# A change to a kernel

A Trainium2 kernel in raw Bass. Each change is traced through the code before it is run; then its result is given, and at the end why.

## The inputs

From the reference program:

~~~python
kernel_name = 'mk_conv_preact_d4_conv_nhwc768_r4_ed9d26'
~~~

The reference program's inputs, by name, type and shape:

~~~text
x: float32 [2, 48, 48, 192]
L0_conv_registers: float32 [16, 192]
L0_conv_qkv_w: float32 [576, 192]
L0_conv_qkv_b: float32 [576]
L0_conv_out_w: float32 [192, 192]
L0_conv_out_b: float32 [192]
L1_conv_in_proj_w: float32 [192, 192]
L1_conv_conv_w: float32 [96, 1, 3, 3]
L1_conv_conv_b: float32 [96]
L1_conv_x_proj_w: float32 [4, 44, 96]
L1_conv_dt_projs_w: float32 [4, 96, 12]
L1_conv_dt_projs_b: float32 [4, 96]
L1_conv_A_logs: float32 [384, 16]
L1_conv_Ds: float32 [384]
L1_conv_out_norm_g: float32 [96]
L1_conv_out_norm_b: float32 [96]
L1_conv_out_proj_w: float32 [192, 96]
L2_conv_in_proj_w: float32 [192, 192]
L2_conv_conv_w: float32 [96, 1, 3, 3]
L2_conv_conv_b: float32 [96]
L2_conv_x_proj_w: float32 [4, 44, 96]
L2_conv_dt_projs_w: float32 [4, 96, 12]
L2_conv_dt_projs_b: float32 [4, 96]
L2_conv_A_logs: float32 [384, 16]
L2_conv_Ds: float32 [384]
L2_conv_out_norm_g: float32 [96]
L2_conv_out_norm_b: float32 [96]
L2_conv_out_proj_w: float32 [192, 96]
L3_conv_qkv_w: float32 [192, 576]
L3_conv_qkv_b: float32 [576]
L3_conv_proj_w: float32 [192, 192]
L3_conv_proj_b: float32 [192]
L3_conv_rel_pos_h: float32 [31, 16]
L3_conv_rel_pos_w: float32 [31, 16]
~~~

## The kernel

This version passes the check below. Parts that the changes do not touch are left out, as marked.

~~~python
from contextlib import ExitStack
import numpy as np
import concourse.bass as bass
from concourse import mybir
F32 = mybir.dt.float32
F16 = mybir.dt.float16
BF16 = mybir.dt.bfloat16
ALU = mybir.AluOpType
ACT = mybir.ActivationFunctionType
AX_X = mybir.AxisListType.X
B, H, W, C = 2, 48, 48, 192
L = H * W
# ... lines 13 to 19 left out
CH = 512
# ... lines 21 to 24 left out
WIN = 7
# ... lines 26 to 36 left out
DI, NS, DT_R, ND = 96, 16, 12, 4
# ... lines 38 to 44 left out
TAB = 2 * RK - 3
A_MOST, DT_LEAST = 2.0 ** 115, 2.0 ** -109
class Chain:
    def __init__(self, eng, sem, base=0):
        self.eng, self.sem, self.base, self.n = eng, sem, base, 0
# ... lines 50 to 53 left out
class Scope:
# ... lines 55 to 63 left out
    def sb(self, name, shape, dtype=F32):
        return self.stack.enter_context(self.nc.sbuf_tensor(f"{self.name}_{name}", shape, dtype))
    def ps(self, name, shape, dtype=F32):
        return self.stack.enter_context(self.nc.psum_tensor(f"{self.name}_{name}", shape, dtype))
    def sem(self, name):
        self.sems.append(self.nc.alloc_semaphore(f"{self.name}_{name}"))
        return self.sems[-1]
    def block(self):
        return self.nc.Block()
def group_norm(nc, name, X, XN, group_mean, load=None, preload=None, stats=None):
    with Scope(nc, name) as s:
# ... lines 75 to 80 left out
        spread = s.sb("spread", [CP, CC * B])
# ... lines 82 to 86 left out
        loaded = [s.sem(f"loaded{i}") for i in range(CC * B)]
        channel_ready, gm_ready, spread_ready, gv_ready = (
            s.sem(n) for n in ("channel", "gm", "spread", "gv"))
# ... lines 90 to 92 left out
        with s.block() as block:
            if load is not None or preload is not None:
                @block.sync
                def _(sp):
                    if load is not None:
                        load(sp, loaded)
# ... lines 99 to 101 left out
            def _(dve):
                link = Chain(dve, own)
                for n, (c, b) in enumerate(parts):
                    if made:
                        break
                    if load is not None:
                        dve.wait_ge(loaded[n], 16)
                    for k, (at, w) in enumerate(STRIPS):
                        last = dve.bn_stats(stats[:, n, k, :], X[:, c, b * L + at:b * L + at + w])
                if not made:
                    link(last)
                for n in range(len(parts)):
                    last = dve.bn_aggr(mv[:, n, :], stats[:, n, :, :].rearrange("p k s -> p (k s)"))
                last.then_inc(channel_ready, 1)
# ... lines 116 to 119 left out
                link(dve.tensor_tensor(spread[:], dev[:], dev[:], ALU.mult))
                link(dve.tensor_tensor(spread[:], spread[:], mv[:, :, 1], ALU.add))
# ... lines 122 to 126 left out
                dve.scalar_tensor_tensor(shift[:], gmean[:], -1.0, rstd[:], ALU.mult, ALU.mult)\
                   .then_inc(affine_ready, 1)
                dve.wait_ge(affine_ready, 1)
                for n, (c, b) in enumerate(parts):
                    if n % 2:
                        dve.tensor_scalar(XN[:, c, b * L:(b + 1) * L], X[:, c, b * L:(b + 1) * L],
                                          rstd[:, n:n + 1], shift[:, n:n + 1], ALU.mult, ALU.add)\
# ... lines 134 to 136 left out
            def _(pe):
# ... lines 138 to 143 left out
                pe.matmul(gv_ps[:, 0:CC * B], group_mean[:, :], spread[:], start=True, stop=True)\
# ... lines 145 to 177 left out
def load_pair(sp, Q, K, parts, h, sems):
    buf = h % len(Q)
    for tile, halves, order, wide in ((Q, parts[0], (0, 0, 1), L), (K, parts[1], (0, 1, 0), LK)):
        for j, part in enumerate(order):
            src = halves[part][h * 2 * HD:(h + 1) * 2 * HD, 0:wide].rearrange("(e d) l -> d e l", e=2)
            sp.dma_start(tile[buf][j * HD:(j + 1) * HD, :, :], src).then_inc(sems[buf], 16)
def l0_front(nc, name, XN, t, w_sb, b_sb, bias, r_sb, loaded, n_loads, VT, parts, Q, K, VC, RV, v_dram, vr_dram,
# ... lines 185 to 188 left out
    with Scope(nc, name) as s:
# ... lines 190 to 201 left out
        def spread(main, fill):
# ... lines 203 to 207 left out
        jobs = (spread(product(0) + product(1), values[0:TILES] + [("v", TOK // 128, NREG)])
                + spread([x for r in range(2, len(rows)) for x in product(r)], values[TILES:]))
        J = len(jobs)
        def counts(kind):
            out, n = [], 0
            for x in jobs:
                n += x[0] == kind
                out.append(n)
# ... lines 216 to 235 left out
        with s.block() as block:
# ... lines 237 to 286 left out
            def _(pe):
                pe.wait_ge(loaded, n_loads)
# ... lines 289 to 306 left out
            def _(act):
                for n, x in enumerate(jobs):
                    if x[0] == "qk":
                        act.wait_ge(valued, nth_qk[n])
                        buffer_free(act, n)
                        act.activation(home(n, hi), raw(n), ACT.Copy).then_inc(rounded, 1)
            @block.vector
            def _(dve):
                dve.wait_ge(loaded, n_loads)
                def front(n):
# ... lines 317 to 326 left out
                    dve.tensor_scalar(value(n), acc[n % NB][0:CP, 0:w], b_sb[:, q * CC + c:q * CC + c + 1],
                                      QUARTER if q else 1.0, ALU.add, ALU.mult).then_inc(valued, 1)
# ... lines 329 to 340 left out
def layer0_attention(nc, t, X, stats, parts_dram, Q, K, VC, RV, v_dram, v_loaded, rv_loaded, loaded, consts, eye, o_dram, sum_dram, inv_dram):
# ... lines 342 to 350 left out
    NP, NS_PS, NR = 12, 3, 2
# ... lines 352 to 356 left out
    with Scope(nc, "l0a") as s:
        VH = [s.sb(f"vh{i}", [128, NPT, 4, VO]) for i in range(4)]
        ones = s.sb("ones", [128, NPT, 4])
        P = s.sb("p", [128, NP, 4, PQ])
# ... lines 361 to 365 left out
        SPREAD = s.sb("spread", [128, QPH, PQ])
# ... lines 367 to 378 left out
        scored, exped, summed, o_taken, mx_made, mx_taken = (
            s.sem(n) for n in ("scored", "exped", "summed", "o_taken", "mx_made", "mx_taken"))
# ... lines 381 to 393 left out
        for h in range(NPAIR + 1):
            for pos, what in enumerate(ring):
# ... lines 396 to 403 left out
                at_unit.setdefault(max(slot, -1), []).append(len(passes))
                passes.append((h, what))
# ... lines 406 to 414 left out
        PPO = HPC // 2
        def load_operand(sp, b, c):
            last = (b * CC + c + 1) * PPO
            sp.wait_ge(out_stored, last * STORES)
# ... lines 419 to 425 left out
        with s.block() as block:
            @block.sync
            def _(sp):
# ... lines 429 to 442 left out
                def normalise(h):
# ... lines 444 to 457 left out
                    for g in range(4):
                        sp.dma_start(SPREAD[32 * g:32 * g + HD, :, :].rearrange("p q l -> p (q l)"),
                                     inv_dram[h:h + 1, g * SPAN:(g + 1) * SPAN].to_broadcast([HD, SPAN]))\
# ... lines 461 to 468 left out
                for h in range(NPAIR):
                    if h >= 1:
                        if 3 <= h + 2 < NPAIR:
                            sp.wait_ge(scored, h * IPH)
                            load_pair(sp, Q, K, parts_dram, h + 2, loaded)
# ... lines 474 to 485 left out
            def _(pool):
# ... lines 487 to 490 left out
                def copy_values(h):
# ... lines 492 to 495 left out
                    vc, rv = VC[g % 2], RV[:, g % (NH // VG), :].unsqueeze(1)
# ... lines 497 to 503 left out
                    for home, cols in heads:
                        pool.tensor_copy(home[0:32, NPW:NPT, 0, :], rv[0:32, :, cols].to_broadcast([32, NPT - NPW, HD]))\
                            .then_inc(v_copied, 1)
                        pool.tensor_copy(home[64:96, 0:NPW, 3, :], rv[64:96, :, cols].to_broadcast([32, NPW, HD]))\
# ... lines 508 to 511 left out
                def divide(h):
                    pool.wait_ge(inv_spread, (h + 1) * STORES)
                    since(pool, out_stored, h * STORES)
                    for r in range(3):
# ... lines 516 to 519 left out
                        pool.tensor_tensor(home, raw, inv, ALU.mult).then_inc(divided, 1)
# ... lines 521 to 529 left out
            def _(pe):
                pe.wait_ge(consts, 16 * 4 * NB)
                pe.wait_ge(cleared, NS_PS + 1)
                def mx_pass(n):
# ... lines 534 to 540 left out
                    if what[1] == 0:
                        pe.wait_ge(loaded[h % NB], LOADS * (h // NB + 1))
# ... lines 543 to 550 left out
                def scores(u):
# ... lines 552 to 554 left out
                    since(pe, exped, u + 1 - NS_PS)
# ... lines 556 to 559 left out
                    places.append((*regs_place(p), slice(L, LK)))
# ... lines 561 to 564 left out
                def values(n):
                    pe.wait_ge(exped, 4 * n + 4)
# ... lines 567 to 569 left out
                    for blk in range(4):
                        for g in range(4):
                            u = 4 * n + g
                            h, e, p = item(u)
                            mm = pe.matmul(o_ps[32 * g:32 * g + VO, 0:PQ], VH[h % 2 * 2 + e][:, p, blk, :],
                                           P[:, u % NP, blk, :], start=blk == 0, stop=blk == 3)
# ... lines 576 to 578 left out
                for u in range(NU):
                    scores(u)
                    for n in at_unit.get(u, []):
# ... lines 582 to 598 left out
            def _(dve):
# ... lines 600 to 602 left out
                def mx_take(n):
                    h, what = passes[n]
                    dve.wait_ge(mx_made, n + 1)
                    if what[0] == "turn":
                        since(dve, shift_loaded, 16 * (h - 1))
                        dve.tensor_scalar(M16[:], mx_ps[n % NR][0:IPH, 0, 0:PQ], -1.0 / SHIFT, None, ALU.mult)\
# ... lines 609 to 625 left out
                for u in range(NU):
                    if u % 4 == TAKE_AT and u >= 4:
                        take_quad(u // 4 - 1)
                    for n in at_unit.get(u, []):
# ... lines 630 to 655 left out
            def _(act):
                for u in range(NU):
                    act.wait_ge(scored, u + 1)
                    since(act, summed, u // 4 - NP // 4 + 1)
                    act.activation(P[:, u % NP, :, :], s_ps[u % NS_PS][:, :, :], ACT.Exp).then_inc(exped, 1)
def ssm_conv(nc, name, XN, late, U, UT, z_dram, u_dram, eye):
    PADW = W + 2
    STRIP = PH * W
    with Scope(nc, name) as s:
        w_sb, cw, cb, loaded = late.cw_in, late.cw, late.cb, late.conv_loaded
# ... lines 666 to 690 left out
        with s.block() as block:
# ... lines 692 to 703 left out
            def _(pe):
                pe.wait_ge(loaded, 48)
# ... lines 706 to 732 left out
            def _(pool):
# ... lines 734 to 737 left out
                pool.wait_ge(loaded, 48)
                for k in range(9):
                    pool.tensor_scalar(diag[:, k, :], eye[0:DI, 0:DI], cw[:, k:k + 1], None, ALU.mult)\
                        .then_inc(diag_made, 1)
            @block.scalar
            def _(act):
                def place(n):
                    b, r = strips[n]
                    act.wait_ge(x_ready, n + 1)
                    act.activation(pad[:, b, 1 + r:1 + r + PH, 1:1 + W],
                                   x_ps[n % 3][:, 0:STRIP].rearrange("p (h w) -> p h w", w=W), ACT.Copy)\
                       .then_inc(placed, 1)
# ... lines 750 to 768 left out
                for n in range(n_s):
                    if n in unit_after:
                        gate_unit(unit_after[n])
                    place(n)
# ... lines 773 to 783 left out
            def _(dve):
                link = Chain(dve, own)
                dve.wait_ge(loaded, 48)
                dve.wait_ge(padded, 4)
                for b, r in DVE_UNITS:
                    dve.wait_ge(placed, placed_for(b, r + UNIT))
                    c = conv[:, b, r * PADW:(r + UNIT) * PADW - 2]
                    for k in range(9):
                        at = (b * (H + 2) + r + k // 3) * PADW + k % 3
                        src = flat[:, at:at + UNIT * PADW - 2]
                        if k == 0:
                            link(dve.tensor_scalar(c, src, cw[:, 0:1], cb[:, 0:1], ALU.mult, ALU.add))
                        else:
                            link(dve.scalar_tensor_tensor(c, src, cw[:, k:k + 1], c, ALU.mult, ALU.add))
                    dve.sem_inc(tapped, 1)
def ssm_prepare(nc, name, t, pre, U, UT, dt_dram, du_dram, bc_dram, late):
# ... lines 800 to 802 left out
    NP = 4
    with Scope(nc, name) as s:
        wx = s.sb("wx", [DI, ND, 2 * NS])
# ... lines 806 to 811 left out
        x_ps = [s.ps(f"x{i}", [128, 2, CH]) for i in range(NP)]
        loaded, folded, placed, made, taken = (
            s.sem(n) for n in ("loaded", "folded", "placed", "made", "taken"))
# ... lines 815 to 823 left out
        with s.block() as block:
            @block.sync
            def _(sp):
                sp.dma_start(wx[:], t[pre + "xw_bc"].rearrange("k p n -> p k n")).then_inc(loaded, 16)
                sp.dma_start(wxdt[:], t[pre + "xw_dt"].rearrange("k p n -> p k n")).then_inc(loaded, 16)
                sp.dma_start(wdt[:], t[pre + "dtwT"].rearrange("k p n -> p k n")).then_inc(loaded, 16)
                sp.dma_start(bias[:], t[pre + "dtb"]).then_inc(loaded, 16)
                for n in range(UNITS):
# ... lines 832 to 838 left out
                    sp.dma_start(du_dram[n], D[:, i, :]).then_inc(du_stored[i], 16)
# ... lines 840 to 843 left out
            def _(pe):
                pe.wait_ge(loaded, 64)
# ... lines 846 to 850 left out
                for n in range(UNITS):
                    _, k = unit(n)
                    for j, (at, w) in enumerate(WIDE):
                        m = n * NW + j
                        if m >= NP:
                            pe.wait_ge(taken, 2 * (m - NP + 1))
                        for y in range(0, w, CH):
                            mm = pe.matmul(x_ps[m % NP][:, y // CH, 0:min(CH, w - y)], weights[:, k, :],
# ... lines 859 to 861 left out
            def _(act):
# ... lines 863 to 865 left out
                act.activation(weights[:, :, 0:DI], x_ps[0][0:DI, 0, 0:ND * DI].rearrange("p (k n) -> p k n", n=DI),
                               ACT.Copy).then_inc(placed, 1)
                act.wait_ge(placed, 2)
                for n in range(UNITS):
# ... lines 870 to 875 left out
                    for j, (at, w) in enumerate(WIDE):
                        m = n * NW + j
                        act.wait_ge(made, m + 1)
                        bank = x_ps[m % NP][:, 0, 0:w] if w <= CH else x_ps[m % NP][:]
                        dt, bc = T[0:DI, i, at:at + w], T[DI:128, i, at:at + w]
                        if w > CH:
                            dt, bc = (x.rearrange("p (y w) -> p y w", w=CH) for x in (dt, bc))
                        act.activation(dt, bank[0:DI], ACT.Softplus, bias=bias[:, k:k + 1]).then_inc(taken, 1)
                        act.activation(bc, bank[DI:128], ACT.Copy).then_inc(taken, 1)
            @block.vector
            def _(dve):
                late.make(dve)
                dve.wait_ge(loaded, 64)
                dve.tensor_copy(weights[:, :, DI:128], wx[:]).then_inc(placed, 1)
                for n in range(UNITS):
                    i = n % 2
                    dt = T[0:DI, i, :]
                    dve.wait_ge(taken, (n + 1) * NW * 2)
                    dve.tensor_scalar(dt, dt, DT_LEAST, None, ALU.max).then_inc(floored, 1)
                    dve.wait_ge(floored, n + 1)
                    if n >= 2:
                        dve.wait_ge(du_stored[i], 16 * (n // 2))
                    dve.tensor_tensor(D[:, i, :], dt, source(n), ALU.mult).then_inc(du_done, 1)
                dve.wait_ge(du_done, UNITS)
class LateConstants:
    def __init__(self, nc, s, t, pre, eye, ones_mean):
        self.t, self.pre, self.eye, self.ones_mean = t, pre, eye, ones_mean
        self.PICK = s.sb("pick", [128, 4, 128])
        self.SUM = s.sb("sum", [128, 4, 32])
        self.A = s.sb("a", [128, ND * 12])
        self.w_sb = s.sb("w", [DI, C])
        self.g = s.sb("g", [DI, 1])
        self.bb = s.sb("b", [DI, 1])
        self.eps = s.sb("eps", [DI, 1])
        self.Dk = s.sb("dk", [DI, ND])
        self.dsum = s.sb("dsum", [DI, 1])
        self.centre = s.sb("centre", [DI, DI])
        self.centre_skip = s.sb("centre_skip", [DI, DI])
        self.cw_in = s.sb("cw_in", [CP, CC, 2 * DI])
        self.cw = s.sb("cw", [DI, 9])
        self.cb = s.sb("cb", [DI, 1])
        self.conv_loaded, self.u_stored = s.sem("conv_loaded"), s.sem("u_stored")
        self.loaded, self.a_capped, self.a_exped, self.a_turned, self.centre_made = (
            s.sem(n) for n in ("loaded", "a_capped", "a_exped", "a_turned", "centre_made"))
    def load(self, sp):
        t, pre = self.t, self.pre
        sp.dma_start(self.cw_in[:], t[pre + "in_wT"].rearrange("(k p) n -> p k n", p=CP)).then_inc(self.conv_loaded, 16)
        sp.dma_start(self.cw[:], t[pre + "conv_w"]).then_inc(self.conv_loaded, 16)
        sp.dma_start(self.cb[:], t[pre + "conv_b"]).then_inc(self.conv_loaded, 16)
        for dst, src in ((self.A, t[pre + "A"]), (self.Dk, t[pre + "D"]), (self.g, t[pre + "norm_g"]),
                         (self.bb, t[pre + "norm_b"]), (self.w_sb, t[pre + "owT"]), (self.PICK, t["pick"]),
                         (self.SUM, t["state_sum"])):
            sp.dma_start(dst[:], src).then_inc(self.loaded, 16)
    def make(self, dve):
        dve.wait_ge(self.loaded, 16 * 7)
        dve.tensor_scalar(self.A[:], self.A[:], 88.0, None, ALU.min).then_inc(self.a_capped, 1)
        dve.memset(self.eps[:], 1e-5).then_inc(self.centre_made, 1)
        dve.tensor_tensor(self.centre[:], self.eye[0:DI, 0:DI], self.ones_mean[:], ALU.subtract)\
           .then_inc(self.centre_made, 1)
        dve.tensor_reduce(self.dsum[:], self.Dk[:], AX_X, ALU.add).then_inc(self.centre_made, 1)
        dve.wait_ge(self.centre_made, 3)
        dve.tensor_scalar(self.centre_skip[:], self.centre[:], self.dsum[:, 0:1], None, ALU.mult)\
           .then_inc(self.centre_made, 1)
        dve.wait_ge(self.a_exped, 1)
        dve.tensor_scalar(self.A[:], self.A[:], A_MOST, -1.0, ALU.min, ALU.mult).then_inc(self.a_turned, 1)
        dve.wait_ge(self.centre_made, 4)
        dve.wait_ge(self.a_turned, 1)
class GateInputs:
    def __init__(self, nc, s):
        self.U0, self.Z0, self.Y0, self.YT0 = (s.sb(n, [DI, L]) for n in ("u0", "z0", "y0", "yt0"))
        self.YS = s.sb("ys", [DI, 2, 768])
        self.u_loaded, self.y_loaded = s.sem("u_loaded"), s.sem("y_loaded")
        self.y_stored = [s.sem(f"y_stored{i}") for i in range(2)]
def ssm_scan(nc, name, t, pre, late, gate, eye, dt_dram, du_dram, bc_dram, u_dram, z_dram, y_dram):
    NG, NT = 4, 3
    NN = NG * NT
    TC = 768
    NC = L // TC
    PASSES = 2 * B * 2
    CHUNKS = PASSES * NC
    STEPS = CHUNKS * NN
    TRIPLES = STEPS // NT
# ... lines 958 to 963 stand in the diff
    with Scope(nc, name) as s:
        PICK, SUM, A, YS, y_stored = late.PICK, late.SUM, late.A, gate.YS, gate.y_stored
        DTU = [s.sb(f"dtu{i}", [128, NT, HALF]) for i in range(2)]
# ... lines 967 to 974 stand in the diff
        da_ps = [s.ps(f"da{i}", [128, 2 * CH]) for i in range(2)]
        du_ps = s.ps("dup", [128, 2 * CH])
# ... lines 977 to 991 stand in the diff
            p, cc = divmod(k, NC)
            d = p % 2
            return k, p, d, (NC - 1 - cc if d else cc), n
        def span(c):
            return slice(c * TC, (c + 1) * TC)
        def halves(dram, p, c, h):
            at = c * TC + h * HALF
            return dram[p, :, at:at + HALF].rearrange("(t e) l -> e t l", t=NT)
        def way(ap, d):
            return ap[:, ::-1] if d else ap
        def nth_y(k):
            p, cc = divmod(k, NC)
            return p // 2 * NC + cc
        def dve_steps_before(st):
            return st // NT * (NT - 1) + st % NT
        with s.block() as block:
            @block.sync
            def _(sp):
                def load_first():
                    for h in range(2):
                        sp.dma_start(DTU[0][64 + 32 * h:96 + 32 * h, :, :], halves(du_dram, 0, 0, h))\
# ... lines 1013 to 1025 stand in the diff
                              .then_inc(loaded[i], 16)
                    if k >= 2:
                        sp.wait_ge(weighted, (k - 1) * NN)
                        sp.wait_ge(pool_multiplied, (k - 1) * NG)
                        sp.wait_ge(multiplied, (k - 1) * NG * (NT - 1))
                    for j, dst in enumerate((REPB, REPC)):
                        sp.dma_start(dst[i][:], bc_dram[2 * p + j, :, span(c)].unsqueeze(0).to_broadcast([8, NS, TC]))\
                          .then_inc(rep_loaded[i], 16)
                def store_y(k):
                    _, p, d, c, _ = place(k * NN)
                    sp.wait_ge(y_taken, k + 1)
# ... lines 1037 to 1044 stand in the diff
                        store_y(k)
                    if k == 2:
                        sp.dma_start(gate.U0[:], u_dram[0]).then_inc(gate.u_loaded, 16)
                    if k == 6:
                        sp.dma_start(gate.Z0[:], z_dram[0]).then_inc(gate.u_loaded, 16)
                    if k == CHUNKS // 2:
                        for x in y_stored:
                            sp.wait_ge(x, 16 * CHUNKS // 8)
                        sp.dma_start(gate.Y0[:], y_dram[1]).then_inc(gate.y_loaded, 16)
                    if k == CHUNKS // 2 + 2:
                        sp.dma_start(gate.YT0[:], y_dram[2]).then_inc(gate.y_loaded, 16)
            @block.tensor
            def _(pe):
                def restore(st, row, out, done):
                    k, p, d, c, n = place(st)
                    g, tl = divmod(n, NT)
                    for h in range(2):
                        rows = slice(row + 32 * h, row + 32 * h + 32)
                        at = MID.start + h * HALF
                        mm = pe.matmul(out[:, at:at + HALF], PICK[rows, g, :], DTU[k % 2][rows, tl, :],
                                       start=True, stop=True)
                    mm.then_inc(done, 1)
                def restore_du(st):
                    k = st // NN
# ... lines 1069 to 1079 stand in the diff
                    g = n // NT
                    cols = slice(k * PIECE, (k + 1) * PIECE)
                    if k == 0:
                        pe.wait_ge(weighted, tr * NT + NT)
                        if g == 0:
                            pe.wait_ge(y_taken, tr // NG)
                    for tl in range(NT):
                        mm = pe.matmul(y_ps[32 * tl:32 * tl + 32, cols], SUM[:, g, :],
                                       SC[:, (tr * NT + tl) % NSC, cols], start=g == 0 and k != 1,
                                       stop=g == NG - 1 and d == 0 and k != 0)
                    if d == 1 and g == NG - 1:
                        for tl in range(NT):
# ... lines 1092 to 1106 stand in the diff
            def _(act):
                for h in range(2):
                    act.dma_start(DTU[0][32 * h:32 * h + 32, :, :], halves(dt_dram, 0, 0, h)).then_inc(loaded[0], 16)
                act.dma_start(REPC[0][:], bc_dram[1, :, span(0)].unsqueeze(0).to_broadcast([8, NS, TC]))\
                   .then_inc(rep_loaded[0], 16)
                def take_y(k):
                    _, p, d, c, _ = place(k * NN)
                    act.wait_ge(piece_summed, (k + 1) * NN)
                    if d == 1 and nth_y(k) >= 2:
# ... lines 1116 to 1132 stand in the diff
                                   scale=A[:, column:column + 1]).then_inc(exped, 1)
                    if st >= NN + LAG - 1 and (st - LAG + 1) % NN == 0:
                        take_y((st - LAG + 1) // NN - 1)
                take_y(CHUNKS - 1)
            @block.vector
            def _(dve):
                def weigh_inputs(st):
                    k, p, d, c, n = place(st)
                    m = dve_steps_before(st)
                    dve.wait_ge(rep_loaded[k % 2], (k // 2 + 1) * 32)
                    if m >= 3:
                        used = m - 3
                        dve.wait_ge(scanned, used // (NT - 1) * NT + used % (NT - 1) + 1)
                    dve.wait_ge(du_made, nth_du[st] + 1)
                    dve.tensor_tensor(BU[:, m % 3, :], du_ps[:, MID], REPB[k % 2][:], ALU.mult).then_inc(multiplied, 1)
                weigh_inputs(0)
                for st in range(STEPS):
                    k, p, d, c, n = place(st)
                    if st + 1 < STEPS and (st + 1) % NT != GP:
# ... lines 1152 to 1158 stand in the diff
                    dve.wait_ge(exped, st + 1)
                    if st >= NN:
                        dve.wait_ge(weighted, st - NN + 1)
                    chained = st // NN % NC
                    if chained:
                        dve.wait_ge(scanned, st - NN + 1)
                    edge = 0 if d else TC - 1
                    dve.tensor_tensor_scan(way(S[:, n, :], d), way(da_ps[st % 2][:, MID], d), way(bu, d),
                                           S[:, n, edge:edge + 1] if chained else 0.0, ALU.mult, ALU.add)\
                       .then_inc(scanned, 1)
            @block.gpsimd
            def _(pool):
                def weigh_inputs(st):
# ... lines 1172 to 1181 stand in the diff
                    k, p, d, c, n = place(st)
                    pool.wait_ge(scanned, st + 1)
                    if st >= NSC:
                        pool.wait_ge(piece_summed, ((st - NSC) // NT + 1) * NT)
                    pool.tensor_tensor(SC[:, st % NSC, :], S[:, n, :], REPC[k % 2][:], ALU.mult).then_inc(weighted, 1)
                    if st % NT == 0 and st + NT + GP < STEPS:
                        weigh_inputs(st + NT + GP)
def ssm_gate(nc, name, late, gate_in, ones_mean, X, stats, u_dram, z_dram, y_dram):
    STRIP = PH * W
    LAG = 2
    NA, NV, NO = 3, 2, 3
    with Scope(nc, name) as s:
        y = [gate_in.Y0, s.sb("y1", [DI, L])]
        yt = [gate_in.YT0, s.sb("yt1", [DI, L])]
        U = [gate_in.U0, s.sb("u1", [DI, L])]
        Z = [gate_in.Z0, s.sb("z1", [DI, L])]
        yc = [s.sb(f"yc{b}", [DI, L]) for b in range(B)]
        YG = [s.sb(f"yg{b}", [DI, L]) for b in range(B)]
        w_sb, g, bb, eps = late.w_sb, late.g, late.bb, late.eps
        centre, centre_skip = late.centre, late.centre_skip
        acc = [s.ps(f"acc{i}", [DI, CH]) for i in range(NA)]
        var_ps = [s.ps(f"var{i}", [DI, CH]) for i in range(NV)]
        out_ps = [s.ps(f"out{i}", [CP, CH]) for i in range(NO)]
        u_loaded, y_loaded, z_loaded = s.sem("u_loaded"), s.sem("y_loaded"), s.sem("z_loaded")
        joined, centred, kept, squared, varied, logged, rooted, scaled, done = (
            s.sem(n) for n in ("joined", "centred", "kept", "squared", "varied", "logged", "rooted", "scaled", "done"))
        projected, added, counted = (s.sem(n) for n in ("projected", "added", "counted"))
        jobs = [(b, r * W) for b in range(B) for r in range(0, H, PH)]
        NJ = len(jobs)
        PER = NJ // B
        pieces = [(n, m) for n in range(NJ) for m in range(CC)]
        def piece(buf, n):
            b, at = jobs[n]
            return buf[b][:, at:at + STRIP]
        def home(i):
            n, m = pieces[i]
            b, at = jobs[n]
            return X[:, m, b * L + at:b * L + at + STRIP]
        with s.block() as block:
            @block.sync
            def _(sp):
                sp.dma_start(U[1][:], u_dram[1]).then_inc(u_loaded, 16)
                for x in gate_in.y_stored:
                    sp.wait_ge(x, 16 * 3 * B)
                sp.dma_start(y[1][:], y_dram[3]).then_inc(y_loaded, 16)
                sp.dma_start(yt[1][:], y_dram[4]).then_inc(y_loaded, 16)
                sp.dma_start(Z[1][:], z_dram[1]).then_inc(z_loaded, 16)
            @block.gpsimd
            def _(pool):
                for n in range(NJ):
                    b, at = jobs[n]
                    if n == 0:
                        pool.wait_ge(gate_in.y_loaded, 32)
                    if n == PER:
                        pool.wait_ge(y_loaded, 32)
                    turned = yt[b][:].rearrange("p (w h) -> p h w", h=H)[:, at // W:at // W + PH, :]
                    mine = piece(y, n).rearrange("p (h w) -> p h w", w=W)
                    pool.tensor_tensor(mine, mine, turned, ALU.add).then_inc(joined, 1)
            @block.tensor
            def _(pe):
                pe.wait_ge(gate_in.u_loaded, 32)
                def centres(n):
                    if n == PER:
                        pe.wait_ge(u_loaded, 16)
                    if n >= NA:
                        pe.wait_ge(kept, n - NA + 1)
                    out = acc[n % NA][:, 0:STRIP]
                    pe.matmul(out, centre_skip[:], piece(U, n), start=True, stop=False)
                    pe.wait_ge(joined, n + 1)
                    pe.matmul(out, centre[:], piece(y, n), start=False, stop=True).then_inc(centred, 1)
                def variance(n):
                    pe.wait_ge(squared, n + 1)
                    if n >= NV:
                        pe.wait_ge(logged, n - NV + 1)
                    pe.matmul(var_ps[n % NV][:, 0:STRIP], ones_mean[:], piece(y, n), start=True, stop=True)\
                      .then_inc(varied, 1)
                def project(n):
                    pe.wait_ge(done, n + 1)
                    for m in range(CC):
                        i = n * CC + m
# ... lines 1262 to 1293 left out
            def _(dve):
# ... lines 1295 to 1298 left out
                def scale(n):
                    dve.wait_ge(rooted, n + 1)
                    dve.wait_ge(kept, n + 1)
                    dve.scalar_tensor_tensor(piece(yc, n), piece(yc, n), g[:, 0:1], piece(y, n), ALU.mult, ALU.mult)\
                       .then_inc(scaled, 1)
                def gate(n):
# ... lines 1305 to 1307 left out
                    dve.scalar_tensor_tensor(piece(YG, n), piece(yc, n), bb[:, 0:1], piece(Z, n), ALU.add, ALU.mult)\
# ... lines 1309 to 1331 left out
                last = CC * (NJ - 1)
                count(last - 2)
                count(last - 1)
                add(last)
                add(last + 1)
                count(last)
                count(last + 1)
                dve.wait_ge(counted, len(pieces))
def l3_front(nc, name, XN, t, w_sb, b_sb, bias, table, last, loaded, n_loads, V, homes, qx_dram, hx_dram):
# ... lines 1341 to 1343 left out
    with Scope(nc, name) as s:
# ... lines 1345 to 1359 left out
        def spread(main, fill):
# ... lines 1361 to 1366 left out
        jobs = (product(0, 0) + spread(terms(0), product(1, 0) + product(1, 1) + values[:FILL])
                + product(0, 1) + spread(terms(1), values[FILL:]))
        J = len(jobs)
        def counts(kinds):
            out, n = [], 0
            for x in jobs:
                n += x[0] in kinds
                out.append(n)
# ... lines 1375 to 1415 left out
        with s.block() as block:
# ... lines 1417 to 1449 left out
            def _(pe):
                pe.wait_ge(loaded, n_loads)
# ... lines 1452 to 1478 left out
            def _(act):
                act.wait_ge(cleared, 4 * B)
                for n, x in enumerate(jobs):
# ... lines 1482 to 1484 left out
                    if x[0] == "qk":
                        act.wait_ge(valued, nth_qk[n])
                        act.activation(qk_home(n, hi), value(n), ACT.Copy).then_inc(rounded, 1)
                    else:
                        act.wait_ge(ready, n + 1)
                        act.activation(rel_home(n, rhi), banked(n), ACT.Copy).then_inc(rounded, 1)
            @block.vector
            def _(dve):
                dve.wait_ge(loaded, n_loads)
                dve.tensor_tensor(table[:], table[:], last[:], ALU.subtract).then_inc(relative, 1)
                dve.wait_ge(cleared, 4 * B)
                def front(n):
# ... lines 1497 to 1505 left out
                    dve.tensor_scalar(value(n), acc[n % NB][0:CP, 0:w], b_sb[:, q * CC + c:q * CC + c + 1],
                                      QUARTER if q else 1.0, ALU.add, ALU.mult).then_inc(valued, 1)
# ... lines 1508 to 1523 left out
def layer3_attention(nc, t, X, out, qx_dram, kx_dram, hx_dram, V, eye, o_dram, sum_dram, inv_dram):
# ... lines 1525 to 1539 left out
    NR, NS_PS, NP = 2, 3, 6
# ... lines 1541 to 1546 left out
    with Scope(nc, "l3a") as s:
# ... lines 1548 to 1550 left out
        P = s.sb("p", [128, NP, HALF])
# ... lines 1552 to 1557 left out
        SPREAD = s.sb("spread", [128, NHALF, QG])
# ... lines 1559 to 1566 left out
        loaded = [s.sem(f"loaded{i}") for i in range(NB)]
# ... lines 1568 to 1572 left out
        scored, exped, summed, o_taken, mx_made, mx_taken, m_made = (
            s.sem(n) for n in ("scored", "exped", "summed", "o_taken", "mx_made", "mx_taken", "m_made"))
# ... lines 1575 to 1587 left out
        def place(unit, what):
            at_unit.setdefault(max(unit, -1), []).append(len(passes))
            passes.append(what)
        for m in range(BH * NMX + TURN_LATER + 1):
# ... lines 1592 to 1595 left out
            if h >= 0 and lag == TURN_LATER:
                turn_of[h] = len(passes)
                place(unit, ("turn", h))
            if m < BH * NMX:
                place(unit, ("mx", m))
# ... lines 1601 to 1606 left out
        def load_keys(sp, head):
            sp.dma_start(K[head % NB][0:3 * HD, :], kx_dram[head, :, :]).then_inc(loaded[head % NB], 16)
        def load_rows(sp, head):
            sp.dma_start(Q[head % NB][QROWS:QROWS + 16, :, :],
                         hx_dram[head, :, :, :].rearrange("(v r) p l -> (r p) v l", v=VAR))\
              .then_inc(loaded[head % NB], 16)
        def load_queries(sp, head, v):
            sp.dma_start(Q[head % NB][0:QROWS, v, :], qx_dram[head, :, :]).then_inc(loaded[head % NB], 16)
# ... lines 1615 to 1628 left out
        def store_inverses(sp, h):
# ... lines 1630 to 1632 left out
            for g in range(4):
                sp.dma_start(SPREAD[32 * g:32 * g + HD, :, :],
                             by_group(inv_dram[h:h + 1, :], g).to_broadcast([HD, NHALF, QG])).then_inc(inv_spread, 16)
# ... lines 1636 to 1654 left out
        with s.block() as block:
# ... lines 1656 to 1704 left out
            def _(pool):
# ... lines 1706 to 1714 left out
                def divide(h):
                    pool.wait_ge(inv_spread, (h + 1) * STORES)
                    since(pool, out_stored, h * STORES)
                    pool.tensor_tensor(NORM[:], OUT[:, h % 2, :, :], SPREAD[:], ALU.mult).then_inc(divided, 1)
# ... lines 1719 to 1726 left out
            def _(pe):
                pe.wait_ge(cleared, 2 * NB + 3)
                def mx_pass(n):
# ... lines 1730 to 1737 left out
                    if x == 0:
                        pe.wait_ge(loaded[h % NB], (h // NB + 1) * LOADS)
# ... lines 1740 to 1748 left out
                def score(u):
# ... lines 1750 to 1755 left out
                    since(pe, exped, u + 1 - NS_PS)
# ... lines 1757 to 1761 left out
                def values(k):
                    h, half, kt = k // KPH, k // KT, k % KT
                    pe.wait_ge(exped, (k + 1) * THIRDS)
# ... lines 1765 to 1768 left out
                    for g in range(4):
                        mm = pe.matmul(o_ps[32 * g:32 * g + 32, 0:QG], VH[h % NB][:, kt, :],
                                       P[:, k % NP, g * QG:(g + 1) * QG], start=kt == 0, stop=kt == KT - 1)
# ... lines 1772 to 1774 left out
                for u in range(NU):
                    score(u)
                    for n in at_unit.get(u, []):
# ... lines 1778 to 1793 left out
            def _(act):
                def take_out(half):
# ... lines 1796 to 1798 left out
                    act.activation(OUT[:, h % 2, half % NHALF, :], o_ps[:, 0:QG], ACT.Copy).then_inc(o_taken, 1)
                act.wait_ge(cleared, 2 * NB + 3)
                for u in range(NU):
                    k, third = divmod(u, THIRDS)
                    act.wait_ge(scored, u + 1)
                    if third == 0:
                        since(act, summed, k - NP + 1)
                    act.activation(P[:, k % NP, third * SW:(third + 1) * SW], s_ps[u % NS_PS][:, 0:SW], ACT.Exp)\
                       .then_inc(exped, 1)
# ... lines 1808 to 1812 left out
            def _(dve):
# ... lines 1814 to 1820 left out
                def mx_take(n):
# ... lines 1822 to 1826 left out
                    if what == "turn":
                        if i >= 1:
                            dve.wait_ge(shift_loaded[(i - 1) % NB], ((i - 1) // NB + 1) * SHIFTS)
                        dve.tensor_scalar(M16[:], mx_ps[n % NR][0:KT, 0, 0:128], -1.0, None, ALU.mult).then_inc(mx_taken, 1)
# ... lines 1831 to 1836 left out
                for u in range(NU):
                    for n in at_unit.get(u, []):
# ... lines 1839 to 1854 left out
def build(nc, t, out):
    with ExitStack() as outer:
        g = Scope(nc, "g")
        outer.enter_context(g)
        X = g.sb("x", [CP, CC, TOK])
# ... lines 1860 to 1874 left out
        with Scope(nc, "l0") as s0:
# ... lines 1876 to 1888 left out
            with Scope(nc, "l0n") as sn:
# ... lines 1890 to 1896 left out
                def weights(sp):
# ... lines 1898 to 1901 left out
                    sp.dma_start(bias[:], t["L0_conv_qkv_b"][2 * C:3 * C].rearrange("(a n) -> a n", a=1)
                                 .to_broadcast([128, C])).then_inc(w_loaded, 16)
# ... lines 1904 to 1909 left out
        for layer in (1, 2):
# ... lines 1911 to 1914 left out
            du_dram = dram(pre + "dup", [B * ND, DI, L], F32)
            bc_dram = dram(pre + "bcp", [B * ND * 2, NS, L], F32)
            y_dram = dram(pre + "y", [B * 2 + 1, DI, L], F32)
            with Scope(nc, pre + "k") as sk:
                late = LateConstants(nc, sk, t, pre, eye, ones_mean)
                with Scope(nc, pre + "u") as su:
# ... lines 1921 to 1926 left out
                    ssm_prepare(nc, pre + "prep", t, pre, U, UT, dt_dram, du_dram, bc_dram, late)
                with Scope(nc, pre + "o") as so:
                    gate_in = GateInputs(nc, so)
                    ssm_scan(nc, pre + "scan", t, pre, late, gate_in, eye, dt_dram, du_dram, bc_dram, u_dram, z_dram, y_dram)
# ... lines 1931 to 1937 left out
        def l3_homes(q, c, b):
            heads = slice(b * NH + c * HPC, b * NH + (c + 1) * HPC)
            x, order = ((qx_dram, (0, 0, 1)), (kx_dram, (0, 1, 0)))[q]
            return [(part, x[heads, j * HD:(j + 1) * HD, :]) for j, part in enumerate(order)]
        with Scope(nc, "l3") as s3:
            V = s3.sb("v", [128, TOK // 128, NH, HD])
            with Scope(nc, "l3n") as sn:
# ... lines 1945 to 1949 left out
                last = sn.sb("last", [CP, 2, 2, TAB, 3])
                w_loaded = sn.sem("w_loaded")
                def weights(sp):
# ... lines 1953 to 1955 left out
                    sp.dma_start(bias[:], t["l3_b"][2 * C:3 * C].rearrange("(a n) -> a n", a=1).to_broadcast([128, C]))\
                      .then_inc(w_loaded, 16)
                    sp.dma_start(table[:], t["l3_rel"][0]).then_inc(w_loaded, 16)
                    sp.dma_start(last[:], t["l3_rel"][1]).then_inc(w_loaded, 16)
                group_norm(nc, "gn3", X, XN, group_mean, preload=weights, stats=stats)
                l3_front(nc, "l3f", XN, t, w_sb, b_sb, bias, table, last, w_loaded, 16 * 5, V, l3_homes, qx_dram, hx_dram)
            layer3_attention(nc, t, X, out, qx_dram, kx_dram, hx_dram, V, eye, ox_dram, sum_dram, inv_dram)
def shape_constants():
# ... lines 1964 to 1968 left out
    k["pick"] = (ch == 8 * np.arange(4)[None, :, None] + np.arange(128)[None, None] // NS).astype(np.float32)
    col = np.arange(32)[None, None]
    k["state_sum"] = (col == 8 * np.arange(4)[None, :, None] + np.arange(128)[:, None, None] // NS).astype(np.float32)
# ... lines 1972 to 1988 left out
    for rows, size, at, base, span in ((0, KH, qh, kr, H), (KH, KW, qw, kc, W)):
        first = np.clip(at - WIN // 2, 0, span - WIN)
        for x in range(size):
            line = base + x
            out_of_reach[rows + line % size, query] = np.where((line >= first) & (line < first + WIN), 0.0, -FAR0)
# ... lines 1994 to 2003 left out
def kernel(**inputs):
# ... lines 2005 to 2024 left out
    for layer in (1, 2):
# ... lines 2026 to 2035 left out
        al = w["A_logs"].reshape(2, 2, 3, 4, 8, NS).transpose(4, 5, 1, 0, 3, 2)
# ... lines 2037 to 2047 left out
~~~

## The check

Each version is built for the chip and then run in the instruction-level simulator with its race detector on. The run must end, and the outputs must be finite and agree with the reference within bounds. A version can fail by a data race, a semaphore race, a deadlock, NaN or inf, wrong values, a read of memory that it has not written, or a refusal by the build. The simulator fills memory that was never written with NaN and refuses most reads of bytes that still belong to an earlier tile.

## Change 1, to the kernel above

~~~diff
--- before.py
+++ after.py
@@ -958,6 +958,7 @@
     PIECE = TC // NT
     NSC = 9
     LAG = 8
+    NP = 4
     GP = NT - 1
     HALF = TC // 2
     MID = slice(CH - HALF, CH + HALF)
@@ -967,8 +968,7 @@
         REPB = [s.sb(f"repb{i}", [128, TC]) for i in range(2)]
         REPC = [s.sb(f"repc{i}", [128, TC]) for i in range(2)]
         BU = s.sb("bu", [128, 3, TC])
-        DUS = s.sb("dus", [128, 2, TC])
-        BUP = s.sb("bup", [128, 2, TC])
+        BUP = s.sb("bup", [128, NP, TC])
         S = s.sb("s", [128, NN, TC])
         SC = s.sb("sc", [128, NSC, TC])
         YF = s.sb("yf", [DI, L])
@@ -977,15 +977,12 @@
         y_ps = s.ps("y", [DI, 2 * CH])
         loaded = [s.sem(f"loaded{i}") for i in range(2)]
         rep_loaded = [s.sem(f"rep_loaded{i}") for i in range(2)]
-        du_made, dt_made, exped, multiplied, du_copied, pool_multiplied = (
-            s.sem(n) for n in ("du_made", "dt_made", "exped", "multiplied", "du_copied", "pool_multiplied"))
+        du_made, dt_made, exped, multiplied, pool_multiplied = (
+            s.sem(n) for n in ("du_made", "dt_made", "exped", "multiplied", "pool_multiplied"))
+        spread = [s.sem(f"spread{i}") for i in range(NP)]
         scanned, weighted, piece_summed, y_taken = (
             s.sem(n) for n in ("scanned", "weighted", "piece_summed", "y_taken"))
-        order = [GP]
-        for st in range(STEPS):
-            nxt = st if st % NT != GP else st + NT
-            if nxt < STEPS:
-                order.append(nxt)
+        order = [st for st in range(STEPS) if st % NT != GP]
         nth_du = {st: n for n, st in enumerate(order)}
         def place(st):
             k, n = divmod(st, NN)
@@ -1013,13 +1010,19 @@
                           .then_inc(loaded[0], 16)
                     sp.dma_start(REPB[0][:], bc_dram[0, :, span(0)].unsqueeze(0).to_broadcast([8, NS, TC]))\
                       .then_inc(rep_loaded[0], 16)
+                def spread_du(tr):
+                    k, p, d, c, n = place(tr * NT + GP)
+                    first = (n % NT) * 32 + n // NT * 8
+                    if tr >= NP:
+                        sp.wait_ge(scanned, (tr - NP) * NT + GP + 1)
+                    sp.dma_start(BUP[:, tr % NP, :], du_dram[p, first:first + 8, span(c)].unsqueeze(1)
+                                 .to_broadcast([8, NS, TC])).then_inc(spread[tr % NP], 16)
                 def load_chunk(k):
                     _, p, d, c, _ = place(k * NN)
                     i = k % 2
                     if k >= 2:
-                        last = (k - 1) * NN
-                        sp.wait_ge(dt_made, last)
-                        sp.wait_ge(du_made, nth_du[last - 1] + 1)
+                        sp.wait_ge(dt_made, (k - 1) * NN)
+                        sp.wait_ge(du_made, (k - 1) * NG * (NT - 1))
                     for row, src in ((64, du_dram), (0, dt_dram)):
                         for h in range(2):
                             sp.dma_start(DTU[i][row + 32 * h:row + 32 * h + 32, :, :], halves(src, p, c, h))\
@@ -1037,8 +1040,15 @@
                     sp.dma_start(y_dram[p // 2 + 1, :, span(c)], YS[:, nth_y(k) % 2, :])\
                       .then_inc(y_stored[nth_y(k) % 2], 16)
                 load_first()
+                spread_du(0)
+                spread_du(1)
                 load_chunk(1)
+                spread_du(2)
+                spread_du(3)
                 for k in range(CHUNKS):
+                    for tr in range((k - 1) * NG + NP, k * NG + NP):
+                        if tr >= NP and tr < TRIPLES:
+                            spread_du(tr)
                     if k + 2 < CHUNKS:
                         load_chunk(k + 2)
                     if place(k * NN)[2]:
@@ -1069,11 +1079,7 @@
                     m = nth_du[st]
                     pe.wait_ge(loaded[k % 2], (k // 2 + 1) * 64)
                     if m >= 1:
-                        before = order[m - 1]
-                        if before % NT == GP:
-                            pe.wait_ge(du_copied, before // NT + 1)
-                        else:
-                            pe.wait_ge(multiplied, dve_steps_before(before) + 1)
+                        pe.wait_ge(multiplied, m)
                     restore(st, 64, du_ps, du_made)
                 def sum_piece(tr, k):
                     _, p, d, c, n = place(tr * NT)
@@ -1092,15 +1098,16 @@
                             mm = pe.matmul(y_ps[32 * tl:32 * tl + 32, cols], eye[0:DI, 32 * tl:32 * tl + 32],
                                            YF[:, c * TC + k * PIECE:c * TC + (k + 1) * PIECE], start=False, stop=k != 0)
                     mm.then_inc(piece_summed, 1)
-                for st in order[0:2]:
-                    restore_du(st)
+                restore_du(0)
                 for st in range(STEPS + LAG):
                     if st < STEPS:
                         if st >= 2:
                             pe.wait_ge(scanned, st - 1)
+                        if st % NN == 0:
+                            pe.wait_ge(loaded[st // NN % 2], (st // NN // 2 + 1) * 64)
                         restore(st, 0, da_ps[st % 2], dt_made)
-                    if st + 2 < len(order):
-                        restore_du(order[st + 2])
+                    if st % NT != GP and nth_du.get(st, len(order)) + 1 < len(order):
+                        restore_du(order[nth_du[st] + 1])
                     if st >= LAG:
                         sum_piece((st - LAG) // NT, (st - LAG) % NT)
             @block.scalar
@@ -1116,17 +1123,8 @@
                         act.wait_ge(y_stored[nth_y(k) % 2], 16 * (nth_y(k) // 2))
                     home = YS[:, nth_y(k) % 2, :] if d else YF[:, span(c)]
                     act.activation(home, y_ps[:, 0:TC], ACT.Copy).then_inc(y_taken, 1)
-                def copy_du(st):
-                    tr = st // NT
-                    act.wait_ge(du_made, nth_du[st] + 1)
-                    if tr >= 2:
-                        act.wait_ge(pool_multiplied, tr - 1)
-                    act.activation(DUS[:, tr % 2, :], du_ps[:, MID], ACT.Copy).then_inc(du_copied, 1)
-                copy_du(GP)
                 for st in range(STEPS):
                     k, p, d, c, n = place(st)
-                    if st % NT == GP and st + NT < STEPS:
-                        copy_du(st + NT)
                     column = p % 4 * NN + n
                     act.wait_ge(dt_made, st + 1)
                     act.activation(da_ps[st % 2][:, MID], da_ps[st % 2][:, MID], ACT.Exp,
@@ -1152,7 +1150,7 @@
                         weigh_inputs(st + 1)
                     if st % NT == GP:
                         dve.wait_ge(pool_multiplied, st // NT + 1)
-                        bu = BUP[:, st // NT % 2, :]
+                        bu = BUP[:, st // NT % NP, :]
                     else:
                         dve.wait_ge(multiplied, dve_steps_before(st) + 1)
                         bu = BU[:, dve_steps_before(st) % 3, :]
@@ -1172,10 +1170,8 @@
                     k = st // NN
                     tr = st // NT
                     pool.wait_ge(rep_loaded[k % 2], (k // 2 + 1) * 32)
-                    pool.wait_ge(du_copied, tr + 1)
-                    if tr >= 2:
-                        pool.wait_ge(scanned, (tr - 2) * NT + GP + 1)
-                    pool.tensor_tensor(BUP[:, tr % 2, :], DUS[:, tr % 2, :], REPB[k % 2][:], ALU.mult)\
+                    pool.wait_ge(spread[tr % NP], 16 * (tr // NP + 1))
+                    pool.tensor_tensor(BUP[:, tr % NP, :], BUP[:, tr % NP, :], REPB[k % 2][:], ALU.mult)\
                         .then_inc(pool_multiplied, 1)
                 weigh_inputs(GP)
                 for st in range(STEPS):
~~~

### Trace

1. Hunks in order.
 - Constants: `NP = 4` is added.
 - Buffers: `DUS` [128, 2, 768] goes; `BUP` grows from 2 slots to `NP` slots.
 - Semaphores: `du_copied` goes; a list `spread` of four comes. `order` now holds only steps with `st % NT != GP`.
 - sync: new `spread_du(tr)` writes `BUP` by DMA from `du_dram`; the `du_made` threshold in `load_chunk` changes; `spread_du` calls go before and into the chunk loop.
 - tensor: `restore_du` no longer waits on `du_copied`; beside its `loaded` wait it waits on `multiplied`; its place in the loop moves; a `loaded` wait is added before `restore` at chunk starts.
 - scalar: `copy_du` and its calls go.
 - vector: the `bu` slot becomes `st // NT % NP`.
 - gpsimd: `weigh_inputs` waits on `spread` and multiplies `BUP` in place; its waits on `du_copied` and `scanned` go.

2. Numbers. L = 2304, TC = 768, NC = 3, NN = 12, NT = 3, NG = 4, GP = 2, PASSES = 8, CHUNKS = 24, STEPS = 288, TRIPLES = 96.

3. Space. `DUS` gave back 2 × 768 × 4 = 6144 bytes per partition and `BUP` takes 6144 more. Net zero.

4. Does the DMA bring the same values as the matmul did? The old path took `PICK[rows, g, :]` against `DTU[...][rows, tl, :]`. `pick` is one where channel e equals 8g + m // 16, and `halves` puts channel tl·32 + e on row e. So output partition m holds channel 32·tl + 8g + m // 16. The new path has `first = (n % NT) * 32 + n // NT * 8`, eight rows, each repeated 16 times by `unsqueeze(1).to_broadcast([8, NS, TC])`. Partition 16a + b gets channel first + a. For n = 11: first = 64 + 24 = 88, rows 88 to 95, inside DI = 96. `c` comes from `place`, already turned for d = 1, and columns stay in natural order, as `way(bu, d)` expects. The values agree. The source may repeat elements; the destination names each once.

5. Operands. `pool.tensor_tensor(BUP[...], BUP[...], REPB[...], ALU.mult)` reads and writes SBUF only, so GpSimd may do it. Input and output are the same addresses, element for element.

6. Slot reuse in `BUP`. `spread_du(4)` waits `scanned >= (4 - 4) * 3 + 3 = 3`, that is the scan of step 2, the last reader of slot 0. That scan itself waited on `pool_multiplied`, so the pool's wait on `spread[0] >= 16` has been met before the second DMA on that semaphore starts. No two DMAs share one `spread` semaphore in flight. The removed pool wait on `scanned` is carried by this one.

7. tensor. `order` = 0, 1, 3, 4, 6, 7, 9, 10, 12, ... `restore_du(0)` runs first; at st = 0 `restore_du(1)` waits `multiplied >= 1`; at st = 1 `restore_du(3)` waits `multiplied >= 2`, met by the vector queue's `weigh_inputs(1)`, which stands before the scan of step 0. At st = 2 nothing is restored. `du_ps` has one holder at a time, and `m` counts exactly the earlier vector multiplies. In `load_chunk(2)`, `du_made >= 1 * 4 * 2 = 8` covers steps 0 to 10 of chunk 0. That count is right, since step 11 no longer uses `du_ps`. The new `loaded` wait supplies what an earlier `restore_du` might otherwise have been relied on for.

8. Now the sync queue as one in-order stream. Before the loop: `load_first()`, `spread_du(0)`, `spread_du(1)`, `load_chunk(1)`, `spread_du(2)`, `spread_du(3)`; none of these waits, as tr < NP and k < 2. Loop k = 0: `range((0 - 1) * 4 + 4, 0 + 4)` = 0..3, and `if tr >= NP` skips all four. Then `load_chunk(2)`. Loop k = 1: `range(4, 8)`, so `spread_du(4)` is the first call there. Triple 4 is therefore issued only after all of `load_chunk(2)` has been passed.

9. What does `load_chunk(2)` wait for? `dt_made >= 12`, `du_made >= 8`, then after the DTU loads `weighted >= (2 - 1) * 12 = 12`, `pool_multiplied >= 4`, `multiplied >= 8`. The question is whether `weighted` can reach 12 before triple 4 is spread.

10. The pool queue by hand. First `weigh_inputs(2)` (triple 0). Then:
 - st = 0: SC step, `weighted` = 1, then `weigh_inputs(5)`, triple 1.
 - st = 3: `weighted` = 4, then `weigh_inputs(8)`, triple 2.
 - st = 6: `weighted` = 7, then `weigh_inputs(11)`, triple 3; `pool_multiplied` = 4.
 - st = 9: it first waits `piece_summed >= ((9 - 9) // 3 + 1) * 3 = 3`, which the PE gives after its LAG of 8 (st = 8 to 10) from scans already reachable; `weighted` = 10. Then `9 % 3 == 0` and 9 + 5 = 14 < 288, so `weigh_inputs(14)` runs, with tr = 14 // 3 = 4.
 That call waits `rep_loaded[1] >= 32`, met by `load_chunk(1)`, and `pool.wait_ge(spread[0], 16 * (4 // 4 + 1))` = 32.

11. `spread[0]` holds 16 from triple 0. The other 16 come only from `spread_du(4)`, on the sync queue behind `weighted >= 12`. `weighted` has one incrementer, the pool's SC multiply; it stands at 10, and the multiplies of steps 10 and 11 come after `weigh_inputs(14)` on the same pool queue. GpSimd's queue is strict FIFO, by the Trainium skill's page on PSUM, so they cannot overtake. Sync waits for pool, pool waits for sync.

12. Could some other line break the cycle? The old pool wait at this point was `du_copied >= 5`, given by the scalar queue, independent of sync's `weighted` wait; that is why the passing version does not lock. The sync stream from `load_first()` to the loop stands whole in the diff, with no other `spread_du`. No engine other than pool adds to `weighted`. The loop's conditions do not depend on data or timing.

13. Does everything before it run, so that this is the stop met? Vector scans steps 0 to 11 with `pool_multiplied` = 4, then 12 and 13, whose `weighted` needs are 1 and 2. At step 14 it waits `pool_multiplied >= 5`, never given. `tensor` then halts on `scanned`, and `scalar` on `dt_made`. All queues stand in layer 1's scan.

14. Remaining place: in-place `BUP` against the scan read. The scan waits `pool_multiplied >= st // NT + 1`, so within the steps reached it reads the multiplied data.

15. Weighing. Data, slots, space and the new thresholds hold. The one fault is the order on the sync queue: triple 4 is spread a chunk behind the pool's prefetch, which reaches into the next chunk at st = 9. It is met on every schedule, before any output of the scan. The forecast is a deadlock, in the first SSM layer, at the boundary of chunk 0 and chunk 1.

Verdict before the run: it deadlocks (chance of passing: 3 in 100).

### Result

The version deadlocked.

~~~text
DeadlockException: Deadlock detected!
simulate(): machine quiescent with 26 timeline(s) still parked — deadlock:
  core 0 I-14878: parked on SemWait { wait: SyncWait { sync_type: semaphore, id: 126, ant_name: Some("l1_scan_weighted"), wait_mode: sem_ge_imm, wait_value: Some(12), wait_reg: None }, receive_overhead_ns: 0 }
  core 0 I-15452: parked on SemWait { wait: SyncWait { sync_type: semaphore, id: 125, ant_name: Some("l1_scan_scanned"), wait_mode: sem_ge_imm, wait_value: Some(15), wait_reg: None }, receive_overhead_ns: 29 }
  core 0 I-18111: parked on SemWait { wait: SyncWait { sync_type: semaphore, id: 117, ant_name: Some("l1_scan_dt_made"), wait_mode: sem_ge_imm, wait_value: Some(17), wait_reg: None }, receive_overhead_ns: 8 }
[cut]
~~~

## Trying a fix

Steps 8 to 11 found it. `l1_scan_weighted` at 12 is sync's wait in `load_chunk(2)`; `l1_scan_scanned` at 15 and `l1_scan_dt_made` at 17 match PE and ACT behind scan 14. The remaining timelines are cut. Each chunk's four spreads must precede `load_chunk(k + 2)` one iteration earlier.

~~~diff
--- before.py
+++ after.py
@@ -1047,6 +1047,6 @@
                 spread_du(3)
                 for k in range(CHUNKS):
-                    for tr in range((k - 1) * NG + NP, k * NG + NP):
-                        if tr >= NP and tr < TRIPLES:
+                    for tr in range(k * NG + NP, (k + 1) * NG + NP):
+                        if tr < TRIPLES:
                             spread_du(tr)
                     if k + 2 < CHUNKS:
~~~

Iteration k now spreads triples 4k + 4 to 4k + 7, waiting at most for `scanned` 12k + 12, which needs only triples already spread. The pool can then reach `weighted` 12k + 12. `store_y(k)` needs scan 12k + 17, hence triple 4k + 5, also issued. Each triple is spread once, through 95, and space is unchanged. The remaining risk is a race beyond the old stop; slot reuse and semaphore waits appear ordered. Chance of passing: 91 in 100.

The patched version passed the check.

The pass confirms that the earlier spreads remove the deadlock; the patched version was not run on a chip. It cures the fault and keeps the change. "Each chunk's four spreads must precede" is too strong: triple 4k + 4 has to, the others need not. Spreading all four first also holds the DTU loads of `load_chunk(k + 2)` behind `scanned` 12k + 12, an order that the fault did not call for.

## Why change 1 failed

On an in-order queue, a DMA that a consumer needs has to stand before any wait that only this consumer's later work can satisfy. The Trainium skill's PSUM page makes GpSimd's queue strict FIFO. Before the change, `du_copied` from the scalar queue fed the pool at this point, independent of sync's `weighted >= 12` wait.

A chip would likely hang too, as the Trainium skill's page on debugging hangs names an unsatisfiable set of semaphore waits as a usual cause; this was not run.

The trace in hindsight. The forecast was right, and by the real cause. Steps 8 to 11 decided it, and step 13 gave the state in which the other queues stop. The patched version keeps the doubled-up `BUP` slots, the in-place multiply, the `du_made` threshold and the single `multiplied` wait unchanged, so its pass settles the doubts of steps 4 to 7 and 14 for the simulator. Nothing decisive rested on left-out lines; the sync stream before the loop is printed whole.

To carry over. When a producer moves to another in-order queue, compare the last item each chunk's waits require there with how far the consumer prefetches past that chunk. Here the pool asks for triple 4 at step 9, before the `weighted` count of 12 that sync waits for.
